# A change to a kernel

A Trainium2 kernel in Tile for eight cores. Each change is traced through the code before it is run; then its result is given, and at the end why.

## The inputs

From the reference program:

~~~python
kernel_name = 'mk_metaformer_d1_conv_nchw384_r4_bbacc4'
~~~

The reference program's inputs, by name, type and shape, before any split over the cores:

~~~text
x: bfloat16 [4, 96, 56, 56]
L0_conv_xl: bfloat16 [1]
L0_conv_qkv_w: bfloat16 [288, 96]
L0_conv_proj_w: bfloat16 [96, 96]
L0_conv_proj_b: bfloat16 [96]
L0_ffn_gate_w: bfloat16 [96, 4]
L0_ffn_gate_b: bfloat16 [4]
L0_ffn_w1: bfloat16 [4, 96, 384]
L0_ffn_b1: bfloat16 [4, 384]
L0_ffn_w2: bfloat16 [4, 384, 96]
L0_ffn_b2: bfloat16 [4, 96]
~~~

## The kernel

This version passes the check below.

~~~python
import numpy as np
import ml_dtypes
import concourse.bass as bass
import concourse.tile as tile
from concourse import mybir
from concourse.libnrt import PhysicalAddress, ArmIdentity
from concourse.replica_groups import get_dma_mask_from_physical
F32 = mybir.dt.float32
BF16 = mybir.dt.bfloat16
ALU = mybir.AluOpType
ACT = mybir.ActivationFunctionType
AX = mybir.AxisListType
C = 96
NT = 16
P = 128
NW = 49
WARM = (6, 1, 8, 2, 6, 4, 0, 1, 5, 0, 4, 3, 1, 2, 1, 0, (0, 0, 0), 0)
def input_shard_spec():
    return {"x": (("core_a", "core_b"), None, "hbm", None)}
def window0(i):
    return min(2 * (i % 4), 5)
def _consts():
    cols = {}
    parts = []
    off = 0
    def add(name, a):
        nonlocal off
        full = np.zeros((128, a.shape[1]), np.float32)
        full[: a.shape[0]] = a
        cols[name] = (off, off + a.shape[1], a.shape[0])
        off += a.shape[1]
        parts.append(full)
    add("c96", 96.0 * np.eye(96) - 1.0)
    add("ident", np.eye(128))
    add("ones", np.ones((128, 1)))
    cols["early"] = (0, off, 128)
    hd = np.arange(96) // 12
    add("hm", (hd[:, None] == np.arange(8)[None, :]).astype(np.float32))
    add("dg", (np.arange(52)[:, None] // 4 == np.arange(13)[None, :]).astype(np.float32))
    p = np.arange(P)
    mask, p7, vm = [], [], []
    for i in range(NT):
        w = 2 * (i % 4) + p // 64
        ok = (w < 7) & ((i < 12) | (p % 64 < 32))
        k = window0(i) + np.arange(12) % 4
        w = np.minimum(w, 6)[:, None]
        mask.append(np.where((k >= w) & (k <= w + 2), 0.0, -1e30))
        vm.append(ok[:, None].astype(np.float32))
        p7.append((ok[:, None] & (w == np.arange(7))) / 64.0)
    add("p7", np.concatenate(p7, 1))
    add("vm", np.concatenate(vm, 1))
    add("mask", np.concatenate(mask, 1))
    g = np.zeros((6, 9))
    g[1:6, 1:8] = 1
    add("ing", g.reshape(1, 54))
    return np.concatenate(parts, 1).astype(ml_dtypes.bfloat16), cols
def kernel(tc, ins, outs):
    nc = tc.nc
    out = outs[0]
    arr, cols = _consts()
    NCC = arr.shape[1]
    ctab = nc.inline_tensor(arr, name="consttab")
    x_d = ins["x"][0].rearrange("c h w -> c (h w)")
    by_logical = {ArmIdentity(q, n=128).logical: ArmIdentity(q, n=128).pa for q in range(128)}
    with tc.sbuf_pool(name="sb", bufs=1) as sb, tc.psum_pool(name="ps", bufs=1) as ps, (
        tc.manual_schedule(
            engines={
                mybir.EngineType.PE, mybir.EngineType.Activation, mybir.EngineType.DVE,
                mybir.EngineType.Pool,
            }
        )
    ):
        nc.scalar.preload_act_table_set("natural_log_exp_and_others")
        def bank(b, name, shape, dt=F32):
            return ps.tile(shape, dt, name=name, offset=2048 * b)
        def opened(recv):
            cm = tc.collective(
                replica_groups=[list(range(8))], shared_outs=[recv], sems=1,
                alternate_barrier_sems=True,
            )
            return cm, cm.__enter__()
        def swap(block, recv, pairs):
            cm, col = block
            (sem,) = col.sems
            for arm in tc.SwitchCoreId([mybir.EngineType.Pool], n=128):
                rank = arm.logical % 8
                peer = by_logical[arm.logical - rank + (rank ^ 1)]
                for to, of in pairs:
                    col.remote_dma(
                        to, of, remote_sem=sem, pid=peer.pnc, routing_id=peer.rid,
                        dma_engine_mask=get_dma_mask_from_physical(
                            arm.pa.phys, peer.phys
                        ),
                    )
                n = bin(get_dma_mask_from_physical(peer.phys, arm.pa.phys)).count("1")
                col.wait_inc(sem, n * len(pairs), acquire=[recv])
            cm.__exit__(None, None, None)
        sfr = sb.tile([C, 2, 7], F32, name="sfr")
        first_swap = opened(sfr[:])
        wz = sb.tile([128, 512], BF16, name="wz")
        nc.vector.memset(wz[:], 0.0)
        def warm(n, cols=512, b=7):
            w = bank(b, "warm", [128, 512])
            for _ in range(n):
                nc.tensor.matmul(
                    w[:, 0:cols], wz[:, 0:128], wz[:, 0:cols], start=True, stop=True
                )
        warm(6)
        XN = sb.tile([C, 1568], BF16, name="XN")
        cst = sb.tile([128, NCC], BF16, name="cst")
        ne = cols["early"][1]
        nc.sync.dma_start(out=XN[:, 0:784], in_=x_d[:, 0:784])
        nc.scalar.dma_start(out=XN[:, 784:], in_=x_d[:, 784:])
        nc.sync.dma_start(out=cst[:, :ne], in_=ctab[:, 0:ne])
        nc.scalar.dma_start(out=cst[:, ne:], in_=ctab[:, ne:])
        def cc(name, rows=None):
            a, b, r = cols[name]
            return cst[: (rows or r), a:b]
        qkvw = sb.tile([C, 3, C], BF16, name="qkvw")
        qv = ins["L0_conv_qkv_w"].rearrange("(h s d) c -> s h d c", s=3, d=12)
        pw = sb.tile([C, C], BF16, name="pw")
        gwt = sb.tile([C, 4], BF16, name="gwt")
        pbt = sb.tile([C, 1], BF16, name="pbt")
        gbt = sb.tile([128, 4], BF16, name="gbt")
        nc.sync.dma_start(out=gwt[:], in_=ins["L0_ffn_gate_w"][:, :])
        for s in range(3):
            nc.sync.dma_start(out=qkvw[:, s, :], in_=qv[s])
        nc.sync.dma_start(out=pw[:], in_=ins["L0_conv_proj_w"][:, :])
        nc.sync.dma_start(out=pbt[:], in_=ins["L0_conv_proj_b"].rearrange("(c o) -> c o", o=1))
        nc.sync.dma_start(
            out=gbt[:],
            in_=ins["L0_ffn_gate_b"].rearrange("(o e) -> o e", o=1).broadcast_to([128, 4]),
        )
        W1 = sb.tile([C + 1, 4, 384], BF16, name="W1")
        nc.sync.dma_start(out=W1[0:C], in_=ins["L0_ffn_w1"].rearrange("e d h -> d e h"))
        nc.sync.dma_start(
            out=W1[C : C + 1], in_=ins["L0_ffn_b1"].rearrange("(o e) h -> o e h", o=1)
        )
        W2 = sb.tile([128, 4, 3, C], BF16, name="W2")
        for e in range(4):
            nc.sync.dma_start(
                out=W2[:, e], in_=ins["L0_ffn_w2"][e].rearrange("(k p) d -> p k d", p=128)
            )
        B2 = sb.tile([65, C], BF16, name="B2")
        nc.gpsimd.memset(B2[:], 0.0)
        nc.sync.dma_start(
            out=B2[:52], in_=ins["L0_ffn_b2"][:, :].unsqueeze(0).broadcast_to([13, 4, C])
        )
        pid_sp = nc.sync.partition_id()
        pid_dve = nc.vector.partition_id()
        half = pid_dve % 2
        other = (pid_dve + 1) % 2
        def const(name, v):
            t = sb.tile([128, 1], F32, name=name)
            nc.vector.memset(t[:], v)
            return t
        eps1 = const("eps1", 1e-6)
        eps2 = const("eps2", 1e-5)
        sfp = sb.tile([C, 6, 9], BF16, name="sfp")
        nc.vector.memset(sfp[:], 0.0)
        XO = sb.tile([C, 1664], BF16, name="XO")
        AT = sb.tile([65, 1664], BF16, name="AT")
        sq2 = sb.tile([C, 1664], BF16, name="sq2")
        TT = sb.tile([C + 1, 1568], BF16, name="TT")
        nc.vector.memset(AT[:], 0.0)
        nc.gpsimd.memset(XO[:, 1568:], 0.0)
        xcs = sb.tile([P, NT, 128], BF16, name="xcs")
        xn = sb.tile([P, NT, 128], BF16, name="xn")
        sq1 = sb.tile([C, 2048], BF16, name="sq1")
        XT = sb.tile([C, 2048], BF16, name="XT")
        for t in (XT, sq1):
            nc.gpsimd.memset(
                t[:, 0:1536].rearrange("c (q y) -> c q y", y=512)[:, :, 448:512], 0.0
            )
            nc.gpsimd.memset(t[:, 1536:], 0.0)
        nc.gpsimd.memset(xcs[:, :, 96:128], 0.0)
        nc.gpsimd.memset(xn[:, :, 96:128], 0.0)
        ones = sb.tile([P, 128], BF16, name="ones")
        nc.gpsimd.memset(ones[:], 1.0)
        Sown = sb.tile([C, 7, 2, 7], F32, name="Sown")
        nc.gpsimd.memset(Sown[:], 0.0)
        Srec = sb.tile([C, 7, 2, 7], F32, name="Srec")
        nc.gpsimd.memset(Srec[:, 0:2], 0.0)
        igt = sb.tile([C, 105], BF16, name="igt")
        nc.gpsimd.memset(igt[:, 104:105], 1.0)
        Ad = sb.tile([P, 4 * 234], BF16, name="Ad")
        nc.gpsimd.memset(Ad[:], 0.0)
        nc.gpsimd.tensor_copy(igt[:, 0:96], cc("ident")[:C, :C])
        Wvm = sb.tile([C, 8, C], BF16, name="Wvm")
        nc.gpsimd.tensor_tensor(
            Wvm[:],
            qkvw[:, 2, :].unsqueeze(1).broadcast_to([C, 8, C]),
            cc("hm").unsqueeze(2).broadcast_to([C, 8, C]),
            ALU.mult,
        )
        qm = sb.tile([C, 9, 36], BF16, name="qm")
        aT = sb.tile([NW, 8, 6, 9], BF16, name="aT")
        po = sb.tile([65, 105], BF16, name="po")
        poc = sb.tile([65, C], BF16, name="poc")
        MT = sb.tile([65, 128], BF16, name="MT")
        GR = ((0, 448), (448, 896), (896, 1344), (1344, 1568))
        offs = (half * 1120, half * 224 + 448, other * 672 + 224)
        last = (other * 1344 + half * 168, other * 1400)
        def windows(t, q):
            if q < 3:
                return t[:, 512 * q : 512 * q + 448]
            return t[:, 1536:1984].rearrange("c (w y) -> c w y", y=64)[:, :, 0:32]
        def by_window(ap):
            return ap.rearrange("c (r w k) -> c w r k", w=7, k=8)
        for q in range(3):
            nc.vector.tensor_copy(
                windows(XT, q).rearrange("c (w r k) -> c w r k", w=7, k=8),
                by_window(XN[:, bass.ds(offs[q], 448)]),
            )
        dst = windows(XT, 3).rearrange("c w (r k) -> c w r k", k=8)
        for r0, r1 in ((0, 1), (1, 4)):
            nc.vector.tensor_copy(
                dst[:, :, r0:r1], by_window(XN[:, bass.ds(last[r0], 56 * (r1 - r0))])
            )
        rs = sb.tile([P, NT], F32, name="rs")
        lnv = sb.tile([P, NT], F32, name="lnv")
        prs = sb.tile([P, NT, 7], BF16, name="prs")
        pss = bank(5, "pss", [128, NT])
        def tiles(q):
            return range(4 * q, 4 * q + 4)
        def ssum(q):
            for i in tiles(q):
                nc.tensor.matmul(
                    pss[:, i : i + 1], sq1[:, i * P : i * P + P], cc("ones")[:C, :],
                    start=True, stop=True,
                )
        def chan(q):
            a, b = GR[q]
            pxc = bank(q % 3, "pxc", [C, 512])[:, 0 : b - a]
            if q == 3:
                pxc = pxc.rearrange("c (w y) -> c w y", w=7)
            nc.tensor.matmul(pxc, cc("c96", C), windows(XT, q), start=True, stop=True)
            nc.scalar.activation(windows(sq1, q), pxc, ACT.Square, scale=1.0 / 96.0)
        def toks(q):
            n = len(tiles(q))
            pxt = bank((3, 4, 6, 3)[q], "pxt", [128, 512])[:, 0 : 96 * n].rearrange(
                "p (t c) -> p t c", c=96
            )
            for t, i in enumerate(tiles(q)):
                nc.tensor.matmul(
                    pxt[:, t, :], XT[:, i * P : i * P + P], cc("c96", C),
                    start=True, stop=True,
                )
            dst = xcs[:, 4 * q : 4 * q + n, 0:96]
            if q == 2:
                nc.scalar.activation(dst, pxt, ACT.Copy, scale=1.0 / 96.0)
            else:
                nc.vector.tensor_scalar(dst, pxt, 1.0 / 96.0, None, ALU.mult)
        chan(0)
        chan(1)
        toks(0)
        chan(2)
        ssum(0)
        toks(1)
        chan(3)
        ssum(1)
        toks(2)
        toks(3)
        ssum(2)
        ssum(3)
        pgc = bank(1, "pgc", [C, 4])
        nc.tensor.matmul(pgc[:], cc("c96", C), gwt[:], start=True, stop=True)
        psw = bank(2, "psw", [C, 2, C])
        for s in range(2):
            nc.tensor.matmul(
                psw[:, s, :], qkvw[:, s, :], cc("ident")[:C, :C], start=True, stop=True
            )
        nc.scalar.activation(lnv[:], pss[:P], ACT.Ln, bias=eps1[:P], scale=1.0 / 96.0)
        nc.scalar.activation(rs[:], lnv[:], ACT.Exp, scale=-0.5)
        nc.scalar.copy(igt[:, 96:100], pgc[:])
        warm(WARM[0], 256)
        nc.vector.tensor_tensor(
            prs[:],
            cc("p7").rearrange("p (t k) -> p t k", k=7),
            rs[:].unsqueeze(2).broadcast_to([P, NT, 7]),
            ALU.mult,
        )
        nc.gpsimd.tensor_tensor(
            xn[:, 8:16, 0:96], xcs[:, 8:16, 0:96],
            rs[:, 8:16].unsqueeze(2).broadcast_to([P, 8, 96]), ALU.mult,
        )
        def normalize(t0, t1):
            for i in range(t0, t1):
                nc.scalar.activation(
                    xn[:, i, 0:96], xcs[:, i, 0:96], ACT.Copy, scale=rs[:, i : i + 1]
                )
        normalize(0, 3)
        psf = [bank((6, 0)[j], "psf", [128, 14]) for j in range(2)]
        for j, qs in enumerate(((3, 2), (1, 0))):
            for q in qs:
                for i in tiles(q):
                    nc.tensor.matmul(
                        psf[j][:, 7 * (q % 2) : 7 * (q % 2) + 7], xcs[:, i, :], prs[:, i, :],
                        start=(i in (12, 4)), stop=True, skip_group_check=True,
                    )
        sfs = sb.tile([C, 2, 7], F32, name="sfs")
        nc.vector.tensor_copy(sfs[:], psf[0][:C].rearrange("c (a b) -> c a b", b=7))
        swap(first_swap, sfr[:], [(sfr[:], sfs[:])])
        nc.scalar.copy(sfp[:, 1:3, 1:8], psf[1][:C].rearrange("c (a b) -> c a b", b=7))
        nc.vector.tensor_copy(sfp[:, 3, 1:8], sfs[:, 0, :])
        second_swap = opened(Srec[:, 2:7])
        normalize(3, 8)
        for t in (qm, aT, po, poc, MT):
            nc.gpsimd.memset(t[:], 0.0)
        nc.gpsimd.memset(sq2[:, 1568:], 0.0)
        nc.gpsimd.memset(TT[C : C + 1, :], 1.0)
        nc.vector.tensor_tensor(igt[:, 100:104], pgc[:], igt[:, 96:100], ALU.subtract)
        rss = sb.tile([P, NT], F32, name="rss")
        nc.vector.tensor_scalar(rss[:], rs[:], float(C) ** -0.5, None, ALU.mult)
        WV = sb.tile([C, 8, 105], BF16, name="WV")
        warm(WARM[1], 256)
        NE = 105
        E = sb.tile([P, NT, 12], F32, name="E")
        sm = sb.tile([P, NT], F32, name="sm")
        rsum = sb.tile([P, NT], F32, name="rsum")
        mx = sb.tile([P, NT], F32, name="mx")
        d = sb.tile([P, NT, 12], F32, name="d")
        HG = ((0, 8), (8, 16))
        def masks(g):
            t0, t1 = HG[g]
            pl = bank(3 + g, "pl", [128, 512])[:, 0 : 12 * (t1 - t0)]
            nc.tensor.matmul(
                pl, cc("ident")[:P, :], cc("mask")[:, 12 * t0 : 12 * t1],
                start=True, stop=True, skip_group_check=True,
            )
            return pl
        def logits(g, pl):
            t0, t1 = HG[g]
            pl3 = pl.rearrange("p (t k) -> p t k", k=12)
            for i in range(t0, t1):
                q = i // 4
                nc.tensor.matmul(
                    pl3[:, i - t0, :],
                    XT[:, i * P : i * P + P],
                    sfp[:, q : q + 3, window0(i) : window0(i) + 4],
                    start=False, stop=True, skip_group_check=True,
                )
            return pl3[:P]
        pl1 = masks(1)
        pl0 = logits(0, masks(0))
        psp = bank(0, "psp", [C, NE])
        nc.tensor.matmul(psp[:], pw[:], igt[:], start=True, stop=True)
        psb = bank(1, "psb", [1, NE])
        nc.tensor.matmul(psb[:], pbt[:], igt[:], start=True, stop=True)
        g0, g1 = (slice(a, b) for a, b in HG)
        nc.vector.tensor_reduce(mx[:, g0], pl0, AX.X, ALU.max)
        nc.vector.tensor_tensor(sfp[:, 4, 1:8], sfs[:, 1, :], sfr[:, 1, :], ALU.add)
        nc.vector.tensor_copy(sfp[:, 5, 1:8], sfr[:, 0, :])
        warm(WARM[9], 256)
        pl1 = logits(1, pl1)
        def b12(a):
            return a.unsqueeze(2).broadcast_to([P, a.shape[1], 12])
        def shift(gs, pl3):
            nc.vector.tensor_tensor(d[:, gs, :], pl3, b12(mx[:, gs]), ALU.subtract)
        def scale(gs):
            nc.vector.tensor_tensor(d[:, gs, :], d[:, gs, :], b12(rss[:, gs]), ALU.mult)
            nc.scalar.activation(E[:, gs, :], d[:, gs, :], ACT.Exp)
        band = Ad[:].rearrange("p (q y) -> p q y", y=234)[:, :, 0:224].rearrange(
            "p q (t k) -> p q t k", k=56
        )[:, :, :, 0:27].rearrange("p q t (r c) -> p q t r c", c=9)[:, :, :, :, 0:4]
        def norm_rows(q0, q1):
            for q in range(q0, q1):
                g = slice(4 * q, 4 * q + 4)
                nc.vector.tensor_tensor(
                    band[:, q],
                    E[:, g, :].rearrange("p t (r c) -> p t r c", c=4),
                    rsum[:, g].unsqueeze(2).unsqueeze(3).broadcast_to([P, 4, 3, 4]),
                    ALU.mult,
                )
        pSA = bank(5, "pSA", [128, 2, 64])
        def sums(t0, t1):
            for v in range(2):
                for i in range(t0, t1):
                    q, t = i // 4, i % 4
                    st = window0(i)
                    one = (
                        ones[:] if q < 3 and t < 3
                        else cc("vm")[:, i : i + 1].broadcast_to([P, 128])
                    )
                    nc.tensor.matmul(
                        pSA[:, v, 9 * q : 9 * q + 27].rearrange("p (r c) -> p r c", c=9)[
                            :, :, st : st + 4
                        ],
                        xn[:, i, :] if v == 0 else one,
                        band[:, q, t],
                        start=(i == 0 and v == 0), stop=True, skip_group_check=True,
                    )
        shift(g0, pl0)
        scale(g0)
        nc.vector.tensor_reduce(mx[:, g1], pl1, AX.X, ALU.max)
        wT = sb.tile([C, 2, C], BF16, name="wT")
        nc.scalar.copy(wT[:], psw[:])
        pT = sb.tile([C, NE], BF16, name="pT")
        nc.scalar.copy(pT[:], psp[:])
        pbe = sb.tile([1, NE], BF16, name="pbe")
        nc.scalar.copy(pbe[:], psb[:])
        warm(WARM[2], 256)
        pwvs = []
        for g in range(2):
            pwv = bank((2, 0)[g], "pwv", [C, 4, NE])
            for h in range(4):
                nc.tensor.matmul(
                    pwv[:, h, :], Wvm[:, 4 * g + h, :], pT[:], start=True, stop=True
                )
            pwvs.append(pwv)
        warm(WARM[15], 256)
        shift(g1, pl1)
        nc.vector.tensor_reduce(sm[:, g0], E[:, g0, :], AX.X, ALU.add)
        scale(g1)
        nc.vector.reciprocal(rsum[:, g0], sm[:, g0])
        norm_rows(0, 2)
        sums(0, 8)
        nc.vector.tensor_reduce(sm[:, g1], E[:, g1, :], AX.X, ALU.add)
        nc.vector.reciprocal(rsum[:, g1], sm[:, g1])
        warm(WARM[14], 256)
        for q in (2, 3):
            norm_rows(q, q + 1)
            sums(4 * q, 4 * q + 4)
        for g in range(2):
            nc.scalar.copy(WV[:, 4 * g : 4 * g + 4, :], pwvs[g][:])
        inner = (
            pSA[:C, :, 0:54].rearrange("c v (a b) -> c a v b", b=9)[:, 1:6, :, 1:8]
        )
        Ssend = sb.tile([C, 5, 2, 7], F32, name="Ssend")
        nc.vector.tensor_copy(Ssend[:, ::-1], inner)
        def place_xo(k0, k1):
            parts = GR[:3] + ((1344, 1400), (1400, 1568))
            for (a, b), off in zip(parts[k0:k1], (offs + last)[k0:k1]):
                nc.vector.tensor_copy(XO[:, a:b], XN[:, bass.ds(off, b - a)])
        place_xo(0, 3)
        swap(second_swap, Srec[:, 2:7], [(Srec[:, 2:7], Ssend[:])])
        nc.scalar.copy(Sown[:, 0:5, 0, :], inner[:, :, 0, :])
        nc.scalar.activation(Sown[:, 0:5, 1, :], inner[:, :, 1, :], ACT.Copy, bias=1e-12)
        B2blk = sb.tile([65, 13, C], BF16, name="B2blk")
        nc.gpsimd.tensor_tensor(
            B2blk[:],
            B2[:].unsqueeze(1).broadcast_to([65, 13, C]),
            cc("dg", 65).unsqueeze(2).broadcast_to([65, 13, C]),
            ALU.mult,
        )
        for g in range(2):
            ptr = bank((6, 0)[g], "ptr", [54, 1024], BF16)
            for t in range(8):
                i = 8 * g + t
                lo = 225 * (i // 4) + 56 * (i % 4) - window0(i)
                nc.tensor.transpose(
                    ptr[:, t * P : t * P + P], Ad[:, lo : lo + 54], cc("ident")
                )
            for q in (2 * g, 2 * g + 1):
                rows = 4 if q == 3 else 8
                nc.scalar.copy(
                    by_window(AT[:54, GR[q][0] : GR[q][1]]),
                    ptr[:, 512 * (q % 2) : 512 * (q % 2) + 448].rearrange(
                        "k (w r c) -> k w r c", w=7, c=8
                    )[:, :, 0:rows, :],
                )
        warm(WARM[4], 256)
        St = sb.tile([C, 7, 2, 7], F32, name="St")
        nc.vector.tensor_tensor(St[:], Sown[:], Srec[:], ALU.add)
        ra = sb.tile([C, 7, 7], F32, name="ra")
        nc.vector.reciprocal(ra[:], St[:, :, 1, :])
        sft = sb.tile([C, 7, 7], BF16, name="sft")
        nc.vector.tensor_tensor(sft[:], St[:, :, 0, :], ra[:], ALU.mult)
        sfl = sft[:].rearrange("c a b -> c (a b)")
        pq = bank(1, "pq", [C, 35])
        pk = bank(2, "pk", [C, NW])
        nc.tensor.matmul(pq[:], wT[:, 0, :], sfl[:, 0:35], start=True, stop=True)
        nc.tensor.matmul(pk[:], wT[:, 1, :], sfl, start=True, stop=True)
        HGR = ((0, 3), (3, 6), (6, 8))
        for h0, h1 in HGR:
            nc.vector.scalar_tensor_tensor(
                qm[:, h0:h1, 0:35],
                pq[:].unsqueeze(1).broadcast_to([C, h1 - h0, 35]),
                12.0 ** -0.5,
                cc("hm")[:, h0:h1].unsqueeze(2).broadcast_to([C, h1 - h0, 35]),
                ALU.mult, ALU.mult,
            )
        kb = sb.tile([C, NW], BF16, name="kb")
        nc.scalar.copy(kb[:], pk[:])
        VP8 = sb.tile([NW, 8, NE], BF16, name="VP8")
        def values(g):
            pvp = bank((3, 4)[g], "pvp", [NW, 4, NE])
            nc.tensor.matmul(
                pvp[:].rearrange("n h o -> n (h o)"), sfl,
                WV[:, 4 * g : 4 * g + 4, :].rearrange("c h o -> c (h o)"),
                start=True, stop=True,
            )
            return pvp
        G = 108
        pvps = [values(0)]
        plg = []
        for i in range(3):
            plg.append(bank((5, 7, 1)[i], f"plg{i}", [G, NW]))
            nc.tensor.matmul(
                plg[i][:], qm[:, 3 * i : 3 * i + 3, :].rearrange("c a b -> c (a b)"), kb[:],
                start=True, stop=True, skip_group_check=True,
            )
        pvps.append(values(1))
        warm(WARM[17], 256, 6)
        NTK = 13
        LCH = (
            (0, 512), (512, 1024), (1024, 1536), (1536, 1568), (1024, 1152), (1152, 1536)
        )
        CH = ((0, 512), (512, 896), (896, 1144), (1144, 1400), (1400, 1568))
        TL = [(128 * t, 128) for t in range(8)] + [
            (1024, 120), (1144, 128), (1272, 128), (1400, 84), (1484, 84)
        ]
        CT = ((0, 4), (4, 7), (7, 9), (9, 11), (11, 13))
        L = [bank(k, f"L{k}", [C, 512]) for k in range(3)]
        sx = bank(6, "sx", [128, 512])
        pg = sx[:, 0:117].rearrange("p (t g) -> p t g", g=9)
        pxd = sx[:C, 128:160]
        pxs = [L[0][:], L[1][:], L[2][:], pxd]
        def rewarm(n):
            for _ in range(n):
                nc.tensor.matmul(
                    sx[:, 256:512], wz[:, 0:128], wz[:, 0:256], start=False, stop=True,
                    skip_group_check=True,
                )
        def spread_heads(i):
            n = (3, 3, 2)[i]
            src = pats[i][:].rearrange("n (h m) -> n h m", m=36)[:, 0:n, 0:35].rearrange(
                "n h (a b) -> n h a b", b=7
            )
            eng = nc.vector.tensor_copy if i < 2 else nc.scalar.copy
            eng(aT[:, 3 * i : 3 * i + n, 1:6, 1:8], src)
        place_xo(3, 5)
        amx = sb.tile([G, 3], F32, name="amx")
        ae = sb.tile([G, 3, NW], F32, name="ae")
        asm = sb.tile([G, 3], F32, name="asm")
        at = sb.tile([G, 3, NW], BF16, name="at")
        pats = []
        for i in range(3):
            nc.vector.tensor_reduce(amx[:, i : i + 1], plg[i][:], AX.X, ALU.max, negate=True)
            nc.scalar.activation(
                ae[:, i, :], plg[i][:], ACT.Exp, bias=amx[:, i : i + 1],
                accum_out=asm[:, i : i + 1],
            )
        for g in range(2):
            nc.scalar.copy(VP8[:, 4 * g : 4 * g + 4, :], pvps[g][:])
        rewarm(WARM[5])
        def residual(k):
            a, b = LCH[k]
            nc.tensor.matmul(pxs[k], cc("c96", C), XO[:, a:b], start=True, stop=False)
        for i in range(3):
            nc.vector.reciprocal(asm[:, i : i + 1], asm[:, i : i + 1])
            nc.vector.tensor_scalar(
                at[:, i, :], ae[:, i, :], asm[:, i : i + 1], None, ALU.mult
            )
        for i in range(3):
            pats.append(bank((5, 7, 3)[i], "pat", [NW, G], BF16))
            nc.tensor.transpose(pats[i][:], at[:, i, :], cc("ident")[:G, :G])
            rewarm(WARM[16][i])
            if i == 1:
                residual(0)
        for i in range(3):
            spread_heads(i)
        ppo = bank(4, "ppo", [54, NE])
        nc.tensor.matmul(ppo[:], cc("ing"), pbe[:], start=True, stop=False)
        for h in range(8):
            nc.tensor.matmul(
                ppo[:], aT[:, h].rearrange("n a b -> n (a b)"), VP8[:, h, :],
                start=False, stop=(h == 7),
            )
        residual(2)
        residual(1)
        rewarm(WARM[7])
        nc.vector.tensor_scalar(
            poc[:54], ppo[:, 0:96], 96.0, ppo[:, 104:105], ALU.mult, ALU.subtract
        )
        nc.scalar.copy(po[:54], ppo[:])
        H = [sb.tile([128, 3, 512], BF16, name=f"h{j}") for j in range(3)]
        bigs = {}
        def bigat(i):
            return i % 2 if i < 17 else (2, 1, 0)[i - 17]
        def hidden(i, k, e):
            a, b = CH[k]
            if i == 0:
                parts = [
                    bank(0, "big", [128, 512]), bank(1, "big", [128, 2, 512])
                ]
                bigs[0] = big = parts
            elif k < 2:
                bigs[i] = big = bank(3 * (i % 2), "big", [128, 3, 512])
            else:
                bigs[i] = big = bank(2 * bigat(i), "bigs", [128, 4, 256])[:, 0:3]
            for j in range(3):
                dst = big[:, j, 0 : b - a] if i else (
                    parts[0][:] if j == 0 else parts[1][:, j - 1, :]
                )
                nc.tensor.matmul(
                    dst, W1[:, e, j * 128 : (j + 1) * 128], TT[:, a:b],
                    start=True, stop=True,
                )
        def first_half(i, k, e):
            n = CH[k][1] - CH[k][0]
            if i not in bigs:
                hidden(i, k, e)
            h = H[i % 3]
            if i == 0:
                nc.scalar.activation(h[:, 1:, :], bigs[0][1][:], ACT.Gelu)
            else:
                nc.scalar.activation(h[:, :, 0:n], bigs[i][:, :, 0:n], ACT.Gelu)
            return h
        for k in (0, 1, 2):
            a, b = LCH[k]
            nc.tensor.matmul(pxs[k], poc[:], AT[:, a:b], start=False, stop=True)
        x2c = sb.tile([C, 1568], BF16, name="x2c")
        def center(k):
            a, b = LCH[k]
            nc.vector.tensor_scalar(x2c[:, a:b], pxs[k], 1.0 / 96.0, None, ALU.mult)
        ln2 = sb.tile([128, NTK], F32, name="ln2")
        rsb = sb.tile([128, NTK], BF16, name="rsb")
        rsn = sb.tile([128, NTK], F32, name="rsn")
        px5 = bank(5, "px5", [128, 512])
        pssa = bank(7, "pssa", [128, 4])
        pssb = px5[:, 0:9]
        def square(k):
            a, b = LCH[k]
            nc.scalar.activation(sq2[:, a:b], pxs[k], ACT.Square, scale=1.0 / 96.0)
        def var(t0, t1, dst):
            for t in range(t0, t1):
                a = TL[t][0]
                nc.tensor.matmul(
                    dst[:, t - t0 : t - t0 + 1], sq2[:, a : a + 128], cc("ones")[:C, :],
                    start=True, stop=True,
                )
        def rln(t0, t1, src):
            nc.scalar.activation(
                ln2[:, t0:t1], src, ACT.Ln, bias=eps2[:], scale=1.0 / 96.0
            )
        def rexp(t0, t1):
            nc.scalar.activation(rsb[:, t0:t1], ln2[:, t0:t1], ACT.Exp, scale=-0.5)
        def spread(k):
            la, lb = LCH[k]
            for t, (a, n) in enumerate(TL):
                lo, hi = max(a, la), min(a + n, lb)
                if lo < hi:
                    nc.tensor.matmul(
                        prb[k][:, lo - la : hi - la],
                        rsb[:, t : t + 1].broadcast_to([128, C]),
                        cc("ident")[:, lo - a : hi - a], start=True, stop=True,
                    )
        def t4(name):
            return sb.tile([128, NTK, 4], F32, name=name)
        def b14(a):
            return a.unsqueeze(2).broadcast_to([128, NTK, 4])
        def norm(k):
            a, b = LCH[k]
            nc.vector.tensor_tensor(TT[0:C, a:b], prb[k][:, : b - a], x2c[:, a:b], ALU.mult)
        square(0)
        center(1)
        for t, (a, n) in enumerate(TL):
            nc.tensor.matmul(
                pg[:, t, :], XO[:, a : a + 128], igt[:, 96:105],
                start=(t == 0), stop=True, skip_group_check=True,
            )
        nc.tensor.matmul(
            pxd, cc("c96", C), XO[:, 1536:1568], start=False, stop=True,
            skip_group_check=True,
        )
        var(0, 4, pssa)
        nc.tensor.matmul(
            pxd, poc[:], AT[:, 1536:1568], start=False, stop=True, skip_group_check=True
        )
        for t, (a, n) in enumerate(TL):
            nc.tensor.matmul(
                pg[:, t, :], AT[:, a : a + 128], po[:, 96:105],
                start=False, stop=True, skip_group_check=True,
            )
        square(2)
        nc.vector.tensor_tensor(sq2[:, 512:1024], x2c[:, 512:1024], x2c[:, 512:1024], ALU.mult)
        rln(0, 4, pssa[:])
        square(3)
        rexp(0, 4)
        center(0)
        nc.scalar.activation(x2c[:, 1024:1536], pxs[2], ACT.Copy, scale=1.0 / 96.0)
        warm(WARM[10], 256, 3)
        prb = {k: bank((3, 7)[k], f"prb{k}", [C, 512]) for k in range(2)}
        prb[3] = px5[:C, 64:96]
        prb[4] = px5[:C, 128:256]
        var(4, 13, pssb)
        spread(0)
        rln(4, 13, pssb)
        nc.scalar.activation(rsn[:], ln2[:], ACT.Exp, scale=-0.5)
        nc.gpsimd.tensor_copy(rsb[:, 4:13], rsn[:, 4:13])
        nc.scalar.preload_act_table_set("gelu_and_others")
        g0 = t4("g0")
        nc.vector.tensor_copy(g0[:], pg[:, :, 0:4])
        mean = sb.tile([128, NTK], F32, name="mean")
        nc.vector.tensor_scalar(mean[:], pg[:, :, 8], 1.0 / 96.0, None, ALU.mult)
        norm(0)
        g1 = t4("g1")
        nc.vector.tensor_tensor(g1[:], pg[:, :, 4:8], g0[:], ALU.add)
        center(3)
        warm(WARM[8], 256, 4)
        spread(3)
        spread(4)
        hidden(0, 0, 0)
        spread(1)
        warm(WARM[12], 256, 6)
        hidden(1, 0, 1)
        warm(WARM[13], 256, 6)
        nc.vector.scalar_tensor_tensor(
            g1[:], g1[:], 1.0 / 96.0, b14(rsn[:]), ALU.mult, ALU.mult
        )
        norm(3)
        nc.vector.tensor_tensor(
            g1[:], g1[:], gbt[:].unsqueeze(1).broadcast_to([128, NTK, 4]), ALU.add
        )
        norm(4)
        gm = sb.tile([128, NTK], F32, name="gm")
        nc.vector.tensor_reduce(gm[:], g1[:], AX.X, ALU.max)
        nc.vector.tensor_tensor(g1[:], g1[:], b14(gm[:]), ALU.subtract)
        th = t4("th")
        nc.scalar.activation(H[0][:, 0, :], bigs[0][0][:], ACT.Gelu)
        nc.scalar.activation(th[:], g1[:], ACT.Tanh, scale=0.5)
        g2 = t4("g2")
        gm2 = sb.tile([128, NTK], F32, name="gm2")
        nc.vector.tensor_scalar(g2[:], g1[:], 0.0, -1e30, ALU.is_ge, ALU.mult)
        nc.vector.tensor_tensor(g2[:], g2[:], g1[:], ALU.add)
        rd = t4("rd")
        nc.vector.tensor_scalar(rd[:], th[:], -1.0, 1.0, ALU.mult, ALU.add)
        nc.vector.tensor_reduce(gm2[:], g2[:], AX.X, ALU.max)
        nc.vector.reciprocal(rd[:], rd[:])
        g3 = t4("g3")
        nc.vector.tensor_tensor(g3[:], g1[:], b14(gm2[:]), ALU.is_ge)
        ge = t4("ge")
        nc.vector.scalar_tensor_tensor(ge[:], th[:], 1.0, rd[:], ALU.add, ALU.mult)
        gz = sb.tile([128, NTK], F32, name="gz")
        nc.vector.tensor_reduce(gz[:], ge[:], AX.X, ALU.add)
        nc.vector.tensor_tensor(g2[:], g3[:], ge[:], ALU.mult)
        gs2 = sb.tile([128, NTK], F32, name="gs2")
        nc.vector.tensor_reduce(gs2[:], g2[:], AX.X, ALU.add)
        nc.vector.scalar_tensor_tensor(gs2[:], gz[:], 1e-9, gs2[:], ALU.mult, ALU.add)
        nc.vector.reciprocal(gs2[:], gs2[:])
        M = t4("M")
        nc.vector.tensor_tensor(M[:], g2[:], b14(gs2[:]), ALU.mult)
        Mb = sb.tile([128, NTK, 4], BF16, name="Mb")
        norm(1)
        nc.vector.tensor_copy(Mb[:], M[:])
        L0 = [sb.tile([C, 4, b - a], BF16, name=f"land{g}") for g, (a, b) in enumerate(CH[:4])]
        L1 = [sb.tile([C, 4, 448], BF16, name=f"back{g}") for g in range(3)]
        LM = sb.tile([C, 4, 392], BF16, name="middle")
        def staged(k):
            return L0[k][:, 0, :] if k < 4 else LM[:, 0, 0:168]
        pieces = (
            ((0, 448, 0, 0), (448, 512, 1, 0)),
            ((0, 384, 1, 64),),
            ((0, 248, 2, 0),),
            ((0, 200, 2, 248), (200, 256, 3, 336)),
            ((0, 84, 3, 168), (84, 168, 3, 252)),
        )
        small = [1]
        def sbank(name, shape, dt=F32):
            small[0] ^= 1
            return bank(6 + small[0], name, shape, dt)
        def gate_bias():
            pmt = bank(7, "pmt", [52, 128], BF16)
            nc.tensor.transpose(pmt[:], Mb[:].rearrange("p t e -> p (t e)"), cc("ident"))
            nc.vector.tensor_copy(MT[:52], pmt[:])
        acc = {}
        def products(k, e, h, b=None):
            py = sbank("py", [128, 4, C]) if b is None else bank(b, "py", [128, 4, C])
            t0, t1 = CT[k]
            for t in range(t0, t1):
                c0 = TL[t][0] - CH[k][0]
                for j in range(3):
                    nc.tensor.matmul(
                        py[:, t - t0, :], h[:, j, c0 : c0 + 128], W2[:, e, j, :],
                        start=(j == 0), stop=(j == 2),
                    )
            return py
        def accumulate(k, e, py, last):
            if e == 0:
                acc[k] = (
                    sb.tile([128, 4, C], F32, name="acc", tag="acc", bufs=2),
                    sb.tile([128, 4, C], BF16, name="accb", tag="accb", bufs=2),
                )
            ac, acb = acc[k]
            t0, t1 = CT[k]
            for t in range(t0, t1):
                m = TL[t][1]
                u = t - t0
                gcol = M[:m, t, e : e + 1]
                prev = mean[:m, t : t + 1].broadcast_to([m, C]) if e == 0 else ac[:m, u, :]
                nc.vector.scalar_tensor_tensor(
                    (acb if last else ac)[:m, u, :], py[:m, u, :], gcol, prev,
                    ALU.mult, ALU.add,
                )
        def second_half(k, e, h, b=None):
            accumulate(k, e, products(k, e, h, b), e == 3)
        def back(pf, k, part, us=None):
            a = CH[k][0]
            t0, t1 = CT[k]
            for t in range(t0, t1):
                if us is not None and t - t0 not in us:
                    continue
                m = TL[t][1]
                c0 = TL[t][0] - a
                nc.tensor.matmul(
                    pf[:, c0 : c0 + m], part[:m, t - t0, :], cc("ident")[:m, :m],
                    start=False, stop=True, skip_group_check=True,
                )
        def biases(k, b=None):
            a = CH[k][0]
            pf = sbank("pf", [C, 512]) if b is None else bank(b, "pf", [C, 512])
            t0, t1 = CT[k]
            for t in range(t0, t1):
                m = TL[t][1]
                c0 = TL[t][0] - a
                nc.tensor.matmul(
                    pf[:, c0 : c0 + m], B2blk[:, t, :], MT[:, :m],
                    start=(t == t0), stop=True, skip_group_check=True,
                )
            return pf
        def emit(pf, k):
            a, b = CH[k]
            nc.vector.tensor_tensor(staged(k), pf[:, : b - a], x2c[:, a:b], ALU.add)
        def finish(k, b=None):
            pf = biases(k, b)
            back(pf, k, acc[k][1])
            emit(pf, k)
        steps = [(k, e) for k in range(5) for e in range(4)]
        hs = {}
        for i in range(16):
            hs[i] = first_half(i, *steps[i])
            if i == 4:
                py = products(0, 2, hs[2])
                gate_bias()
                accumulate(0, 2, py, False)
            elif i >= 2:
                second_half(*steps[i - 2], hs[i - 2])
            if i >= 3 and steps[i - 3][1] == 3:
                k = steps[i - 3][0]
                finish(k, (None, 4, 5)[k])
            if i == 9:
                prb[5] = bank(5, "prb2", [C, 512])
                spread(5)
                norm(5)
        hs[16] = first_half(16, 4, 0)
        second_half(3, 2, hs[14])
        hs[17] = first_half(17, 4, 1)
        second_half(3, 3, hs[15])
        hs[18] = first_half(18, 4, 2)
        second_half(4, 0, hs[16])
        hs[19] = first_half(19, 4, 3)
        finish(3, 4)
        pfs = []
        for u, t in enumerate(range(*CT[4])):
            pfs.append(bank((5, 3)[u], "pf", [C, 512]))
            nc.tensor.matmul(
                pfs[u][:, : TL[t][1]], B2blk[:, t, :], MT[:, : TL[t][1]],
                start=True, stop=True, skip_group_check=True,
            )
        accumulate(4, 1, products(4, 1, hs[17]), True)
        yb = sb.tile([128, 2, 2, C], BF16, name="yb")
        t0 = CT[4][0]
        ms = [TL[t][1] for t in range(*CT[4])]
        py = products(4, 2, hs[18])
        pyl = []
        for u, t in enumerate(range(*CT[4])):
            pyl.append(bank((0, 2)[u], "pyl", [128, C]))
            c0 = TL[t][0] - CH[4][0]
            for j in range(3):
                nc.tensor.matmul(
                    pyl[u][:], hs[19][:, j, c0 : c0 + 128], W2[:, 3, j, :],
                    start=(j == 0), stop=(j == 2),
                )
        def scaled(u, e, src):
            m = ms[u]
            nc.scalar.activation(
                yb[:m, e - 2, u, :], src[:m], ACT.Copy, scale=M[:m, t0 + u, e : e + 1]
            )
        scaled(0, 2, py[:, 0, :])
        scaled(0, 3, pyl[0])
        scaled(1, 2, py[:, 1, :])
        m = ms[1]
        nc.vector.tensor_scalar(
            yb[:m, 1, 1, :], pyl[1][:m], M[:m, t0 + 1, 3:4], None, ALU.mult
        )
        for u in range(2):
            t = t0 + u
            lo, m = TL[t]
            for part in (acc[4][1], yb[:, 0], yb[:, 1]):
                nc.tensor.matmul(
                    pfs[u][:, :m], part[:m, u, :], cc("ident")[:m, :m],
                    start=False, stop=True, skip_group_check=True,
                )
            c0 = lo - CH[4][0]
            nc.vector.tensor_tensor(
                staged(4)[:, c0 : c0 + m], pfs[u][:, :m], x2c[:, lo : lo + m], ALU.add
            )
        places = [t[:, 1:4] for t in L0] + [t[:] for t in L1]
        places += [LM[:, 0, 168:392], LM[:, 1:4, :]]
        def place(d, img, lo, n):
            t = L1[d] if d < 3 else LM
            return t[:, img, lo : lo + n]
        arrived = []
        for k in range(5):
            got = [L0[k][:, 1:4]] if k < 4 else [LM[:, 0, 168:336], LM[:, 1:4, 0:336]]
            if k < 4:
                for n0, n1, d, lo in pieces[k]:
                    t = L1[d] if d < 3 else LM
                    got.append(t[:, :, lo : lo + n1 - n0])
            arrived.append(got)
        with tc.collective(
            replica_groups=[list(range(8))], shared_outs=places, sems=5
        ) as col:
            sems = col.sems
            for arm in tc.SwitchCoreId([mybir.EngineType.Pool], n=128):
                rank = arm.logical % 8
                first = arm.logical - rank
                dst = by_logical[first]
                img = rank // 2
                if rank == 0:
                    col.wait_entry_barrier(synchronizes=places)
                for k in range(5):
                    if rank == 0:
                        tot = sum(
                            bin(get_dma_mask_from_physical(
                                by_logical[first + q].phys, dst.phys)).count("1")
                            * (len(pieces[k]) if q % 2 or k == 4 else 1)
                            for q in range(1, 8)
                        )
                        col.wait_inc(sems[k], tot, acquire=arrived[k])
                        continue
                    mask = get_dma_mask_from_physical(arm.pa.phys, dst.phys)
                    if rank % 2:
                        moves = [
                            (place(d, img, lo, n1 - n0), staged(k)[:, n0:n1])
                            for n0, n1, d, lo in pieces[k]
                        ]
                    elif k < 4:
                        moves = [(L0[k][:, img, :], staged(k))]
                    else:
                        moves = [
                            (LM[:, img, n0:n1], staged(k)[:, n0:n1])
                            for n0, n1, _, _ in pieces[k]
                        ]
                    for to, of in moves:
                        col.remote_dma(
                            to, of, remote_sem=sems[k], pid=dst.pnc, routing_id=dst.rid,
                            dma_engine_mask=mask,
                        )
            o = out.rearrange("i c h w -> c i (h w)")
            def store(d, src):
                nc.sync.dma_start(
                    out=o[:, :, d : d + src.shape[2]], in_=src, cond=(pid_sp == 0)
                )
            store(0, L0[0][:])
            store(2688, L1[0][:])
            store(512, L0[1][:])
            store(2240, L1[1][:])
            store(896, L0[2][:])
            store(1792, L1[2][:, :, 0:192])
            store(1144, L0[3][:])
            store(1984, L1[2][:, :, 192:448])
            store(1400, LM[:])
~~~

## The check

Each version is built for the chip and then run in the instruction-level simulator with its race detector on. The run must end, and the outputs must be finite and agree with the reference within bounds. A version can fail by a data race, a semaphore race, a deadlock, NaN or inf, wrong values, a read of memory that it has not written, or a refusal by the build. The simulator fills memory that was never written with NaN and refuses most reads of bytes that still belong to an earlier tile. Tile gives a tile its slot at its first write; tiles of one tag take their slots in the order in which the code first writes them, while other ready work may be reordered; a deadlock over slots is found when the kernel is built.

## Change 1, to the kernel above

~~~diff
--- before.py
+++ after.py
@@ -14,7 +14,7 @@
 NT = 16
 P = 128
 NW = 49
-WARM = (6, 1, 8, 2, 6, 4, 0, 1, 5, 0, 4, 3, 1, 2, 1, 0, (0, 0, 0), 0)
+WARM = (6, 1, 8, 2, 6, 2, 0, 1, 5, 0, 2, 3, 1, 2, 1, 0, (0, 0, 0), 0)
 def input_shard_spec():
     return {"x": (("core_a", "core_b"), None, "hbm", None)}
 def window0(i):
@@ -529,10 +529,10 @@
             )
             eng = nc.vector.tensor_copy if i < 2 else nc.scalar.copy
             eng(aT[:, 3 * i : 3 * i + n, 1:6, 1:8], src)
-        place_xo(3, 5)
         amx = sb.tile([G, 3], F32, name="amx")
         ae = sb.tile([G, 3, NW], F32, name="ae")
         asm = sb.tile([G, 3], F32, name="asm")
+        nc.scalar.copy(VP8[:, 0:4, :], pvps[0][:])
         at = sb.tile([G, 3, NW], BF16, name="at")
         pats = []
         for i in range(3):
@@ -541,12 +541,12 @@
                 ae[:, i, :], plg[i][:], ACT.Exp, bias=amx[:, i : i + 1],
                 accum_out=asm[:, i : i + 1],
             )
-        for g in range(2):
-            nc.scalar.copy(VP8[:, 4 * g : 4 * g + 4, :], pvps[g][:])
-        rewarm(WARM[5])
+        nc.scalar.copy(VP8[:, 4:8, :], pvps[1][:])
         def residual(k):
             a, b = LCH[k]
             nc.tensor.matmul(pxs[k], cc("c96", C), XO[:, a:b], start=True, stop=False)
+        rewarm(WARM[5])
+        residual(0)
         for i in range(3):
             nc.vector.reciprocal(asm[:, i : i + 1], asm[:, i : i + 1])
             nc.vector.tensor_scalar(
@@ -557,9 +557,10 @@
             nc.tensor.transpose(pats[i][:], at[:, i, :], cc("ident")[:G, :G])
             rewarm(WARM[16][i])
             if i == 1:
-                residual(0)
+                residual(1)
         for i in range(3):
             spread_heads(i)
+        place_xo(3, 5)
         ppo = bank(4, "ppo", [54, NE])
         nc.tensor.matmul(ppo[:], cc("ing"), pbe[:], start=True, stop=False)
         for h in range(8):
@@ -568,7 +569,6 @@
                 start=False, stop=(h == 7),
             )
         residual(2)
-        residual(1)
         rewarm(WARM[7])
         nc.vector.tensor_scalar(
             poc[:54], ppo[:, 0:96], 96.0, ppo[:, 104:105], ALU.mult, ALU.subtract
~~~

### Trace

1. Hunks in order.
   - `WARM[5]` goes 4→2 (`rewarm`, `sx`, bank 6) and `WARM[10]` 4→2 (`warm`, bank 3).
   - `place_xo(3, 5)` leaves its place before `amx`. The `VP8[:, 0:4, :]` copy (from `pvps[0]`, bank 3) moves ahead of the softmax loop.
   - The `VP8[:, 4:8, :]` copy (from `pvps[1]`, bank 4) stays after that loop. `rewarm(WARM[5])` moves below `def residual`, and `residual(0)` (bank 0) follows it.
   - At `i == 1` of the transpose loop, `residual(1)` (bank 1) replaces `residual(0)`. `place_xo(3, 5)` now follows `spread_heads`.
   - The later `residual(1)` is removed; `residual(2)` (bank 2) stays.

2. WARM counts. Index 5 of the tuple is the sixth entry and index 10 the eleventh; both stay nonzero. `rewarm(2)` still writes only `sx[:, 256:512]` with zero operands. Those columns overlap neither `pg` (0:117) nor `pxd` (128:160). `pg`'s first matmul with `start=(t == 0)` clears the bank's bits afterwards, so four or two dummies leave the same bits for `pg`. The bank 3 `warm` tile is still created between `pat` 2 and `prb0`, only shorter.

3. Does any residual now read XO columns before they are written? `place_xo(0, 3)` runs much earlier and writes 0:448, 448:896 and 896:1344. `residual(0)` reads `LCH[0]` = 0:512 and `residual(1)` reads 512:1024, both inside 0:1344. `residual(2)` reads 1024:1536, which needs `place_xo(3, 5)` writing 1344:1400 and 1400:1568. In the new order that call stands before `residual(2)`, so the dependency on the DVE copies is seen.

4. Other readers of the tail. The gate matmuls read `XO[:, a : a + 128]` up to 1484+128 = 1612, and the `pxd` matmul reads 1536:1568; both come after the move. Columns 1568:1664 come from the early `nc.gpsimd.memset(XO[:, 1568:], 0.0)`. XN and the `last` offsets are unchanged by the move.

5. Bank 1: `plg[2]` is `bank((5, 7, 1)[i], ...)`, i.e. bank 1, while `L[1]` is also bank 1. Could `residual(1)` overwrite logits that are still needed? The last readers of `plg[2]` are `tensor_reduce` into `amx[:, 2:3]` (DVE) and the `Exp` of i = 2 (ACT). Both stand in the first loop, which finishes in code order before the transpose loop begins. `L[1]`'s first write therefore has to wait for the release of `plg2` by those two, and neither of them depends on `residual(1)`.

6. Banks 0 and 2. Bank 0 last held `ptr` of g = 1, read by the `AT` copies on ACT before the exps. `residual(0)` waits for those. Bank 2 last held `pk`, read by `kb`; its place is unchanged.

7. VP8 and banks 3 and 4. `pvps[0]` is written by `values(0)` before the logits, so the early ACT copy has its producer earlier on PE. `pat` for i = 2 takes bank 3 after that copy, and `ppo` takes bank 4 after the `VP8[:, 4:8, :]` copy. The two slices, 0:4 and 4:8, cover all eight heads that the `ppo` loop reads.

8. Can the manual order produce a cycle?
   - PE: `residual(0)`, transposes 0 and 1, `residual(1)`, transpose 2, `ppo`, `residual(2)`.
   - DVE: three reduces, reciprocals and `at`, `spread_heads` 0 and 1, the XO tail, `poc`.
   - ACT: VP8 low, three exps, VP8 high, `spread_heads(2)`, `po`.
   - DVE's tail copies need only XN and earlier DVE work; its head copies need transposes 0 and 1. `residual(1)` needs ACT's third exp, which needs only `plg[2]` and `amx`. Every edge points backward, so no cycle closes.

9. Accumulation groups. Each residual opens its own bank with `start=True, stop=False`. Between that and the matching `poc` matmul, the intervening matmuls target banks 3 to 7 or a different residual bank. The Trainium skill's PSUM page says `first_mm` clears only the bank × quadrants written, so no open sum loses its bits.

10. Names. `residual` is defined before its first call. `pxs`, `rewarm`, `pvps` and `VP8` all exist above. Engines and operand memories are those of the instructions moved: ACT copies PSUM to SBUF, and DVE copies SBUF to SBUF.

11. Weighing. The riskiest new access is `residual(1)` into bank 1, over `plg[2]`; it is closed by the `Exp` loop that ends before it and by the tile release. Next is `residual(2)` on the XO tail, closed by `place_xo(3, 5)` above it. Values are the same sums in the same per-bank order. The forecast is a pass.

Verdict before the run: it passes the check (chance of passing: 95 in 100).

### Result

The version passed the check.

## Why change 1 passed

A near version read memory that it had not written, or went out of bounds:

~~~text
concourse.bass_interp.WorkerFailure: Worker process crashed during simulation: 1 (exit code 1), 2 (exit code 1), 3 (exit code 1), 4 (exit code 1), 5 (exit code 1), 6 (exit code 1)
Worker 1 raised RuntimeError: Attempt to read data for sbuf tensor XO_156 (id: 21) accessed memory that's partially uninitialized
(The other workers' errors are in this exception's `raised`, and on stderr.)
~~~

From that version to this one:

~~~diff
--- before.py
+++ after.py
@@ -547,5 +547,5 @@
             nc.tensor.matmul(pxs[k], cc("c96", C), XO[:, a:b], start=True, stop=False)
         rewarm(WARM[5])
-        residual(2)
+        residual(0)
         for i in range(3):
             nc.vector.reciprocal(asm[:, i : i + 1], asm[:, i : i + 1])
@@ -558,5 +558,5 @@
             rewarm(WARM[16][i])
             if i == 1:
-                residual(0)
+                residual(1)
         for i in range(3):
             spread_heads(i)
@@ -569,5 +569,5 @@
                 start=False, stop=(h == 7),
             )
-        residual(1)
+        residual(2)
         rewarm(WARM[7])
         nc.vector.tensor_scalar(
~~~

The change moves `place_xo(3, 5)`, the writer of `XO[:, 1344:1400]` and `XO[:, 1400:1568]`, below `spread_heads`. The easiest break is a residual matmul that reads those columns before that call. `residual(k)` reads `XO[:, a:b]` from `LCH`: k = 0 takes 0:512, k = 1 takes 512:1024, k = 2 takes 1024:1536.

In this version the two residuals above the moved call are 0 and 1. `place_xo(0, 3)` wrote 0:1344 much earlier, so both read written bytes. `residual(2)`, which needs 1344:1536 from the tail, stands after `place_xo(3, 5)`; the `pxd` and gate matmuls come later still.

The near version had `residual(2)` right after `rewarm(WARM[5])`. Its message names `XO_156` as "partially uninitialized", which fits: 1024:1344 was written, while 1344:1536 was not. Its differing lines only permute the three residual calls.

The deciding rule comes from the code and the message: a read placed in the code before the write has no producer to depend on, so nothing makes it wait.

On a chip. No chip run of this version is shown, and a pass in the simulator leaves that open.

The trace in hindsight. Step 3 decided it: it matched each residual's columns with the `place_xo` ranges, and put `residual(2)` after the tail copies. The recounts hold: 1484+128 = 1612, and `residual(0)` and `residual(1)` stay below 1344.

No statement of the trace is false. Step 2 holds too: "four or two dummies" leave `pg` unaffected for `WARM[5]`, and the bank 3 `warm` tile is created between `pat` 2 and `prb0`.

Step 8's "Every edge points backward" for the residual moves is settled by the pass, as is the bank 1 doubt of step 5. No step rested on left-out lines.

To carry over. When a copy that fills the tail of a buffer is moved later, list every reader between its old and new place with its exact column range, and check that each stays inside what earlier copies wrote.
